# A change to a kernel

A Trainium2 kernel in Tile for eight cores. Each change is traced through the code before it is run; then its result is given, and at the end why.

## The inputs

From the reference program:

~~~python
kernel_name = 'mk_adj_resnorm_d2_adj_256_554312'
~~~

The reference program's inputs, by name, type and shape, before any split over the cores:

~~~text
x: bfloat16 [128, 128, 256]
adj: bfloat16 [128, 128, 128]
L0_gnn_W_t: bfloat16 [256, 256]
L0_gnn_b_t: bfloat16 [256]
L0_gnn_W_h: bfloat16 [256, 256]
L0_gnn_theta: bfloat16 [256, 256]
L1_gnn_w_se: bfloat16 [3, 256]
L1_gnn_b_se: bfloat16 [3]
L1_gnn_conv1_w: bfloat16 [256, 256, 1]
L1_gnn_bn1_g: bfloat16 [256]
L1_gnn_bn1_b: bfloat16 [256]
L1_gnn_bn1_m: bfloat16 [256]
L1_gnn_bn1_v: bfloat16 [256]
L1_gnn_conv2_w: bfloat16 [256, 256, 17]
L1_gnn_bn2_g: bfloat16 [256]
L1_gnn_bn2_b: bfloat16 [256]
L1_gnn_bn2_m: bfloat16 [256]
L1_gnn_bn2_v: bfloat16 [256]
L1_gnn_w_msg: bfloat16 [256, 256]
L1_gnn_b_msg: bfloat16 [256]
L1_gnn_w_ih: bfloat16 [768, 512]
L1_gnn_b_ih: bfloat16 [768]
L1_gnn_w_hh: bfloat16 [768, 256]
L1_gnn_b_hh: bfloat16 [768]
~~~

## The kernel

This version passes the check below.

~~~python
from types import SimpleNamespace
import concourse.bass as bass
from concourse import mybir
from concourse.libnrt import PhysicalAddress, logical_to_physical_core_id
from concourse.masks import make_identity
from concourse.replica_groups import get_dma_mask_from_physical
BF = mybir.dt.bfloat16
F32 = mybir.dt.float32
ACT = mybir.ActivationFunctionType
ALU = mybir.AluOpType
AX = mybir.AxisListType
PSB = {"A": 3, "X": 1, "Y": 1, "Z": 1, "B": 2}
G = 4
NG = 4
DEL = 0.25
EPS = 1e-5
def input_shard_spec():
    ax = ("core_a", "core_b", "hbm")
    return {
        "x": (ax, None, None), "adj": (ax, None, None),
        "L1_gnn_conv2_w": (None, "hbm", None),
        "L1_gnn_w_ih": (ax, None), "L1_gnn_w_hh": (ax, None),
    }
def kernel(tc, ins, outs):
    nc = tc.nc
    V, S, P, T, SY = nc.vector, nc.scalar, nc.gpsimd, nc.tensor, nc.sync
    out = outs[0][:, :, :]
    I = {k: v[tuple(slice(None) for _ in v.shape)] for k, v in ins.items()}
    with (
        tc.sbuf_pool(name="const", bufs=1) as cp,
        tc.sbuf_pool(name="work", bufs=2) as wp,
        tc.sbuf_pool(name="small", bufs=3) as sp,
        tc.psum_pool(name="ps", bufs=1) as pp,
    ):
        def psf(name="pf", tag="A"):
            return pp.tile([128, 512], F32, tag=tag, name=name, bufs=PSB[tag])
        def psb(name="pb", tag="A"):
            return pp.tile([128, 1024], BF, tag=tag, name=name, bufs=PSB[tag])
        nat = tc.sbuf_pool(name="nat", bufs=1)
        np_ = nat.__enter__()
        RW = cp.tile([128, 8, 1088], BF, name="RW")
        SW = cp.tile([128, 8, 1280], BF, name="SW")
        W16 = cp.tile([128, 2, 256], BF, name="W16")
        GWr = np_.tile([128, 8, 576], BF, name="GWr")
        GW = cp.tile([128, 6, 768], BF, name="GW")
        land = [nc.dram_tensor(f"land{g}", [7, 128, G * 256], BF)[:, :, :] for g in range(NG - 1)]
        lands = [cp.tile([128, 7, 2, 256], BF, name=f"lands{h}") for h in range(2)]
        spid = S.partition_id()
        vpid = V.partition_id()
        xg, ag = [], []
        for g in range(NG):
            xg.append(cp.tile([128, G, 256], BF, name=f"x{g}"))
            ag.append(cp.tile([128, G, 128], BF, name=f"adj{g}"))
        def load_group(g, q=SY):
            q.dma_start(out=xg[g][:], in_=I["x"][g * G:(g + 1) * G].rearrange("b n d -> n b d"))
            q.dma_start(out=ag[g][:], in_=I["adj"][g * G:(g + 1) * G].rearrange("b n m -> n b m"))
        w2n = np_.tile([128, 2, 128 * 17], BF, name="w2n")
        thWh = cp.tile([128, 2, 512], BF, name="thWh")
        Wt = cp.tile([128, 2, 256], BF, name="Wt")
        gwn = np_.tile([96, 768], BF, name="gwn")
        w1n = np_.tile([128, 2, 256], BF, name="w1n")
        wmn = np_.tile([128, 2, 256], BF, name="wmn")
        wsn = np_.tile([128, 256], BF, name="wsn")
        btr = cp.tile([128, 256], BF, name="btr")
        ones0 = cp.tile([128, 128], BF, name="ones0")
        onec = cp.tile([128, 1], BF, name="onec")
        negdel = cp.tile([128, 1], BF, name="negdel")
        halfneg = cp.tile([128, 16], F32, name="halfneg")
        ident = cp.tile([128, 128], BF, name="ident")
        bse = cp.tile([3, 1], BF, name="bse")
        vec = {}
        def loadvec(q, nm, n):
            t = cp.tile([128, n], BF, name="v_" + nm)
            q.dma_start(out=t[:], in_=I["L1_gnn_" + nm].rearrange("(j p) -> p j", p=128))
            vec[nm] = t
        V.memset(btr[:], 0.0)
        V.memset(onec[:], 1.0)
        V.memset(ones0[:], 0.0)
        V.memset(ones0[0:1, :], 1.0)
        V.memset(negdel[:], -DEL)
        posdel = cp.tile([128, 1], F32, name="posdel")
        V.memset(posdel[:], DEL)
        V.memset(wsn[:], 0.0)
        V.memset(halfneg[:], -0.5)
        make_identity(nc, ident[:])
        SY.dma_start(out=xg[0][:], in_=I["x"][0:G].rearrange("b n d -> n b d"))
        S.dma_start(out=ag[0][:], in_=I["adj"][0:G].rearrange("b n m -> n b m"))
        SY.dma_start(out=thWh[:, :, 0:256], in_=I["L0_gnn_theta"].rearrange("(k p) e -> p k e", p=128))
        S.dma_start(out=thWh[:, :, 256:512], in_=I["L0_gnn_W_h"].rearrange("(k p) e -> p k e", p=128))
        SY.dma_start(out=wmn[:], in_=I["L1_gnn_w_msg"].rearrange("(j p) c -> p j c", p=128))
        for nm in ("bn1_v", "bn1_g", "bn1_m", "bn1_b"):
            loadvec(P, nm, 2)
        loadvec(P, "b_hh", 6)
        loadvec(SY, "b_msg", 2)
        SY.dma_start(out=Wt[:], in_=I["L0_gnn_W_t"].rearrange("(k p) e -> p k e", p=128))
        SY.dma_start(out=w2n[:, 0], in_=I["L1_gnn_conv2_w"][0:128].rearrange("o c t -> o (c t)"))
        SY.dma_start(out=btr[0:1, :], in_=I["L0_gnn_b_t"].unsqueeze(0))
        SY.dma_start(out=wsn[0:3, :], in_=I["L1_gnn_w_se"])
        SY.dma_start(out=bse[:], in_=I["L1_gnn_b_se"].unsqueeze(1))
        SY.dma_start(out=w2n[:, 1], in_=I["L1_gnn_conv2_w"][128:256].rearrange("o c t -> o (c t)"))
        load_group(1)
        SY.dma_start(out=w1n[:], in_=I["L1_gnn_conv1_w"].rearrange("(j p) c t -> p j (c t)", p=128))
        SY.dma_start(out=gwn[:, 0:512], in_=I["L1_gnn_w_ih"][:, :])
        SY.dma_start(out=gwn[:, 512:768], in_=I["L1_gnn_w_hh"][:, :])
        for nm in ("bn2_v", "bn2_g", "bn2_m", "bn2_b"):
            loadvec(SY, nm, 2)
        loadvec(SY, "b_ih", 6)
        def rsqrt(dst, src, n):
            P.tensor_tensor(out=dst, in0=src, in1=halfneg[:, 0:n], op=ALU.pow)
        cc_ctx = tc.collective(replica_groups=[list(range(8))], shared_outs=[RW[:], SW[:], GWr[:], lands[0][:], lands[1][:]] + land, sems=4 + NG)
        cc = cc_ctx.__enter__()
        SL = "R p f -> S p R f"
        phs, Ut, UT1, UT2 = [], [], [], []
        for i in range(2):
            t = cp.tile([128, 2, G, 4, 38], BF, name=f"ph{i}")
            V.memset(t[:].rearrange("p k b f n -> p (k b f) n")[:, :, 0:2], 0.0)
            V.memset(t[:].rearrange("p k b f n -> p (k b f) n")[:, :, 34:38], 0.0)
            phs.append(t)
            t = cp.tile([128, G, 128], BF, name=f"Ut{i}")
            V.memset(t[:], 0.0)
            V.memset(t[:, :, 5:7], 1.0)
            V.memset(t[:, :, 35:37], 1.0)
            Ut.append(t)
            t = cp.tile([128, 512], BF, name=f"UT1{i}")
            V.memset(t[:], 0.0)
            UT1.append(t)
            t = cp.tile([128, 512], BF, name=f"UT2{i}")
            V.memset(t[:], 0.0)
            UT2.append(t)
        K = tc.keep_in_program_order
        w2r = np_.tile([128, 2, 5, 128], BF, name="w2r")
        why = "the index is below 8, so its half is below 4"
        vtap = nc.s_assert_within(vpid >> 1, 0, 3, skip_runtime_bounds_check_because=why) * 4
        scol = nc.s_assert_within(spid >> 1, 0, 3, skip_runtime_bounds_check_because=why) * 64
        def pick_taps(ob):
            wv = w2n[:].rearrange("p k (c t) -> p k t c", t=17)
            V.tensor_copy(out=w2r[:, ob, 0:4], in_=wv[:, ob, bass.ds(vtap, 4)])
            V.tensor_copy(out=w2r[:, ob, 4], in_=wv[:, ob, 16])
        def share_raw():
            rw = np_.tile([128, 1088], BF, name="rw")
            pt, p16 = psb("w2p"), psb("w16")
            for ob in range(2):
                for t in range(4):
                    T.transpose(pt[:, t * 256 + ob * 128:t * 256 + (ob + 1) * 128], w2r[:, ob, t], ident[:])
                T.transpose(p16[:, ob * 128:(ob + 1) * 128], w2r[:, ob, 4], ident[:])
            S.copy(out=rw[:, 0:1024], in_=pt[:])
            S.copy(out=rw[:, 1024:1088], in_=p16[:, bass.ds(scol, 64)])
            return cc.remote_dma_broadcast_einops(RW[:], rw[:], remote_sem=cc.sems[0], repeat=SL)
        def share_sums():
            sw = np_.tile([128, 1280], BF, name="sw")
            for i, qs in enumerate((((0, 2), (1, 3)), ((0, 1), (2, 3)), ((0, 1, 2, 3),))):
                pq = psf("sums", "XYZ"[i])
                for q, taps in enumerate(qs):
                    for ob in range(2):
                        for t in taps:
                            T.matmul(pq[:, q * 256 + ob * 128:q * 256 + (ob + 1) * 128], lhsT=w2r[:, ob, t], rhs=ident[:], start=t == taps[0], stop=t == taps[-1])
                n = len(qs) * 256
                S.copy(out=sw[:, i * 512:i * 512 + n], in_=pq[:, 0:n])
            cc.remote_dma_broadcast_einops(SW[:], sw[:], remote_sem=cc.sems[1], repeat=SL)
        def share_gru():
            pt = psb("gwp", "B")
            for k in range(6):
                K(T.transpose(pt[:, k * 96:(k + 1) * 96], gwn[:, k * 128:(k + 1) * 128], ident[0:96, 0:96]))
            gw = np_.tile([128, 576], BF, name="gw")
            K(S.copy(out=gw[:], in_=pt[:, 0:576]))
            cc.remote_dma_broadcast_einops(GWr[:], gw[:], remote_sem=cc.sems[2], repeat=SL)
        def share_wait(inc):
            cc.wait_inc(cc.sems[0], inc, acquire=[RW[:]], expected_ns=6500)
            cc.wait_inc(cc.sems[1], inc, acquire=[SW[:]], expected_ns=7000)
            cc.wait_inc(cc.sems[2], inc, acquire=[GWr[:]], expected_ns=7000)
        def merge_tap16():
            K(S.copy(out=W16[:].rearrange("p k (v o) -> p k v o", v=4),
                   in_=RW[:, :, 1024:1088].rearrange("p (v k) o -> p k v o", k=2)))
        def merge_weights():
            for k in range(6):
                K(P.tensor_copy(out=GW[:, k].rearrange("p (r o) -> p r o", r=8), in_=GWr[:, :, k * 96:(k + 1) * 96]))
        def rawW(t, kb, ob):
            if t == 16:
                return W16[:, kb, ob * 128:(ob + 1) * 128]
            o = (t % 4) * 256 + ob * 128
            return RW[:, (t // 4) * 2 + kb, o:o + 128]
        def sumW(q, v, kb, ob):
            if v == 4:
                return rawW(16, kb, ob)
            return SW[:, 2 * v + kb, q * 256 + ob * 128:q * 256 + (ob + 1) * 128]
        def gruW(k, j):
            return GW[:, k, j * 128:(j + 1) * 128]
        sc, bb = {}, {}
        b1 = cp.tile([128, 2], F32, name="b1")
        b2 = cp.tile([128, 2], F32, name="b2")
        w1T = cp.tile([128, 2, 256], BF, name="w1T")
        wmT = cp.tile([128, 2, 256], BF, name="wmT")
        wsT = cp.tile([128, 2, 128], BF, name="wsT")
        def bn_consts(k):
            ve = cp.tile([128, 2], F32, name="ve" + k)
            K(P.tensor_scalar(out=ve[:], in0=vec[f"bn{k}_v"][:], scalar1=EPS, scalar2=None, op0=ALU.add))
            rs = cp.tile([128, 2], F32, name="rs" + k)
            rsqrt(rs[:], ve[:], 2)
            sc[k] = cp.tile([128, 2], F32, name="sc" + k)
            P.tensor_tensor(out=sc[k][:], in0=rs[:], in1=vec[f"bn{k}_g"][:], op=ALU.mult)
            t1 = cp.tile([128, 2], F32, name="t1" + k)
            P.tensor_tensor(out=t1[:], in0=sc[k][:], in1=vec[f"bn{k}_m"][:], op=ALU.mult)
            bb[k] = cp.tile([128, 2], F32, name="bb" + k)
            P.tensor_tensor(out=bb[k][:], in0=vec[f"bn{k}_b"][:], in1=t1[:], op=ALU.subtract)
        def fold_biases():
            def fold_bias(w, bias_ap, n, e):
                npart = w.shape[0]
                sm = sp.tile([npart, n], F32, tag="fsm", name="fsm")
                be = sp.tile([npart, n], F32, tag="fbe", name="fbe")
                be2 = sp.tile([npart, n], F32, tag="fbe2", name="fbe2")
                e.tensor_reduce(out=sm[:], in_=w, axis=AX.X, op=ALU.add)
                e.tensor_scalar(out=be[:], in0=sm[:], scalar1=-DEL, scalar2=None, op0=ALU.mult)
                e.tensor_tensor(out=be2[:], in0=be[:], in1=bias_ap, op=ALU.add)
                for q in range(n):
                    e.tensor_scalar(out=be[:, q:q + 1], in0=be2[:, q:q + 1], scalar1=1.0 / (256 * DEL), scalar2=None, op0=ALU.mult)
                    e.tensor_scalar(out=w[:, q], in0=w[:, q], scalar1=be[:, q:q + 1], scalar2=None, op0=ALU.add)
            return (lambda: fold_bias(wmn[:], vec["b_msg"][:], 2, V)), (lambda: fold_bias(wsn[0:3].unsqueeze(1), bse[:], 1, V))
        def transposes(srcs, dst_flat, tag="B"):
            pt = psb("wtp", tag)
            for q, s_ in enumerate(srcs):
                T.transpose(pt[:, q * 128:(q + 1) * 128], s_, ident[:])
            S.copy(out=dst_flat, in_=pt[:, 0:len(srcs) * 128])
        def conv1_weights():
            transposes([w1n[:, ob, kb * 128:(kb + 1) * 128] for kb in range(2) for ob in range(2)],
                       w1T[:].rearrange("p k o -> p (k o)"))
            pw = psf("w1s", "Z")
            for ob in range(2):
                for kb in range(2):
                    T.matmul(pw[:, ob:ob + 1], lhsT=w1T[:, kb, ob * 128:(ob + 1) * 128], rhs=negdel[:], start=kb == 0, stop=kb == 1)
            return pw
        def conv1_bias(pw):
            V.tensor_tensor(out=b1[:], in0=pw[:, 0:2], in1=sc["1"][:], op=ALU.mult)
            V.tensor_tensor(out=b1[:], in0=b1[:], in1=bb["1"][:], op=ALU.add)
        def conv2_bias():
            bn_consts("2")
            P.tensor_scalar(out=b2[:], in0=bb["2"][:], scalar1=DEL, scalar2=None, op0=ALU.subtract)
        def msg_weights():
            transposes([wmn[:, ob, kb * 128:(kb + 1) * 128] for kb in range(2) for ob in range(2)],
                       wmT[:].rearrange("p k o -> p (k o)"))
            transposes([wsn[:, kb * 128:(kb + 1) * 128] for kb in range(2)], wsT[:].rearrange("p k o -> p (k o)"))
        brz = cp.tile([128, 4], F32, name="brz")
        bhn = cp.tile([128, 2], F32, name="bhn")
        hbhn = cp.tile([128, 2], F32, name="hbhn")
        bin_ = cp.tile([128, 2], F32, name="bin")
        def gru_bias():
            pw = psf("hhs", "B")
            for j in range(6):
                for kb in range(2):
                    T.matmul(pw[:, j:j + 1], lhsT=gruW(4 + kb, j), rhs=negdel[:], start=kb == 0, stop=kb == 1)
            bs_ = sp.tile([128, 6], F32, tag="bsum", name="bsum")
            V.tensor_tensor(out=bs_[:], in0=pw[:, 0:6], in1=vec["b_hh"][:], op=ALU.add)
            V.tensor_copy(out=bhn[:], in_=bs_[:, 4:6])
            V.tensor_scalar(out=hbhn[:], in0=bs_[:, 4:6], scalar1=0.5, scalar2=None, op0=ALU.mult)
            K(V.tensor_copy(out=bin_[:], in_=vec["b_ih"][:, 4:6]))
            V.tensor_tensor(out=brz[:], in0=bs_[:, 0:4], in1=vec["b_ih"][:, 0:4], op=ALU.add)
            V.tensor_scalar(out=brz[:], in0=brz[:], scalar1=0.5, scalar2=None, op0=ALU.mult)
        def norm_coeffs(mv, eps):
            rs = sp.tile([128, G], F32, tag="rs", name="rs")
            ve = sp.tile([128, G], F32, tag="ve", name="ve")
            V.tensor_scalar(out=ve[:], in0=mv[:, :, 1], scalar1=eps, scalar2=None, op0=ALU.add)
            rsqrt(rs[:], ve[:], G)
            nb = sp.tile([128, G], F32, tag="nb", name="nb")
            V.scalar_tensor_tensor(out=nb[:], in0=mv[:, :, 0], scalar=-1.0, in1=rs[:], op0=ALU.mult, op1=ALU.mult)
            return rs, nb
        def stageL0(g):
            start = g < 2
            x, a = xg[g], ag[g]
            fl = lambda t: t[:].rearrange("p b d -> p (b d)")
            xT = wp.tile([128, 2, 512], BF, tag="xT", name="xT")
            aT = wp.tile([128, 512], BF, tag="aT", name="aT", bufs=4)
            dege = sp.tile([128, G], F32, tag="dege", name="dege")
            nrm = sp.tile([128, G], F32, tag="nrm", name="nrm")
            fs = wp.tile([128, G, 256], BF, tag="fs", name="fs")
            het = wp.tile([128, G, 256], BF, tag="het", name="het")
            tg = wp.tile([128, G, 256], BF, tag="tg", name="tg")
            gate = wp.tile([128, G, 256], BF, tag="gate", name="gate")
            s1 = wp.tile([128, G, 256], BF, tag="s1", name="s1")
            h2 = lambda t, h: t[:, 2 * h:2 * h + 2].rearrange("p b d -> p (b d)")
            m = SimpleNamespace(x=x, aT=aT, het=het, gate=gate, s1=s1)
            def turn_x():
                pt = psb("xTp", "B")
                for kb in range(2):
                    for b in range(G):
                        T.transpose(pt[:, kb * 512 + b * 128:kb * 512 + (b + 1) * 128], x[:, b, kb * 128:(kb + 1) * 128], ident[:])
                S.copy(out=xT[:].rearrange("p k n -> p (k n)"), in_=pt[:])
            def turn_a():
                pt = psb("aTp", "B")
                for b in range(G):
                    T.transpose(pt[:, b * 128:(b + 1) * 128], a[:, b], ident[:])
                S.copy(out=aT[:], in_=pt[:, 0:512])
            def degrees():
                if start:
                    deg = sp.tile([128, G], F32, tag="degs", name="degs")
                    V.tensor_reduce(out=deg[:], in_=a[:], axis=AX.X, op=ALU.add)
                    src = deg[:]
                else:
                    pdeg = psf("deg", "B")
                    for b in range(G):
                        T.matmul(pdeg[:, b:b + 1], lhsT=aT[:, b * 128:(b + 1) * 128], rhs=onec[:], start=True, stop=True)
                    src = pdeg[:, 0:G]
                V.tensor_scalar(out=dege[:], in0=src, scalar1=1e-6, scalar2=None, op0=ALU.add)
            def norms():
                rsqrt(nrm[:], dege[:], G)
            def theta_wh(b, het_on_v=False):
                pf = psf("fh")
                for kb in range(2):
                    T.matmul(pf[:], lhsT=xT[:, kb, b * 128:(b + 1) * 128], rhs=thWh[:, kb], start=kb == 0, stop=kb == 1)
                S.activation(out=fs[:, b], in_=pf[:, 0:256], func=ACT.Copy, scale=nrm[:, b:b + 1])
                if het_on_v:
                    V.tensor_copy(out=het[:, b], in_=pf[:, 256:512])
                else:
                    S.copy(out=het[:, b], in_=pf[:, 256:512])
            def gates(h):
                pg = psf("gate", "XY"[h] if start else "A")
                for q in range(2):
                    b = 2 * h + q
                    dst = pg[:, q * 256:(q + 1) * 256]
                    for kb in range(2):
                        T.matmul(dst, lhsT=xT[:, kb, b * 128:(b + 1) * 128], rhs=Wt[:, kb], start=kb == 0, stop=False)
                    T.matmul(dst, lhsT=ones0[:], rhs=btr[:], start=False, stop=True)
                S.activation(out=h2(tg, h), in_=pg[:], func=ACT.Tanh, scale=0.5)
            def gate_half(h):
                V.tensor_scalar(out=h2(gate, h), in0=h2(tg, h), scalar1=0.5, scalar2=0.5, op0=ALU.mult, op1=ALU.add)
            def fhom(h):
                ph = psf("fhom", "Z" if start and h == 0 else "A")
                for q in range(2):
                    b = 2 * h + q
                    T.matmul(ph[:, q * 256:(q + 1) * 256], lhsT=aT[:, b * 128:(b + 1) * 128], rhs=fs[:, b], start=True, stop=True)
                return ph
            def mix(h, ph, qs=(0, 1)):
                for q in qs:
                    b = 2 * h + q
                    V.scalar_tensor_tensor(out=s1[:, b], in0=ph[:, q * 256:(q + 1) * 256], scalar=nrm[:, b:b + 1], in1=het[:, b], op0=ALU.mult, op1=ALU.subtract)
            def front():
                turn_x()
                turn_a()
                degrees()
                norms()
                for b in range(G):
                    theta_wh(b)
                gates(0)
                gates(1)
                V.tensor_scalar(out=fl(gate), in0=fl(tg), scalar1=0.5, scalar2=0.5, op0=ALU.mult, op1=ALU.add)
                for h in range(2):
                    mix(h, fhom(h))
            m.turn_x, m.turn_a, m.degrees, m.norms, m.theta_wh, m.gates, m.gate_half = turn_x, turn_a, degrees, norms, theta_wh, gates, gate_half
            m.fhom, m.mix, m.front = fhom, mix, front
            return m
        def stageL0b(g, m):
            x, aT, het, gate, s1 = m.x, m.aT, m.het, m.gate, m.s1
            h2 = lambda t, h: t[:, 2 * h:2 * h + 2].rearrange("p b d -> p (b d)")
            u1 = wp.tile([128, G, 256], BF, tag="tg", name="u1")
            o = wp.tile([128, G, 256], BF, tag="o", name="o")
            om = wp.tile([128, G, 256], BF, tag="gate", name="om")
            ee = wp.tile([128, G, 256], BF, tag="het", name="ee")
            rl = wp.tile([128, G, 256], BF, tag="s1", name="rl")
            qq = wp.tile([128, G, 256], BF, tag="tg", name="qq")
            yy = wp.tile([128, G, 256], BF, tag="fs", name="yy")
            x1 = wp.tile([128, G, 256], BF, tag="x1", name="x1")
            mv = sp.tile([128, G, 2], F32, tag="mv", name="mv")
            rs = sp.tile([128, G], F32, tag="rs", name="rs")
            x1T = wp.tile([128, 2, 512], BF, tag="x1T", name="x1T", bufs=4)
            n = SimpleNamespace()
            def elu_a(h):
                V.tensor_tensor(out=h2(u1, h), in0=h2(gate, h), in1=h2(s1, h), op=ALU.mult)
            def elu_b(h):
                V.tensor_tensor(out=h2(o, h), in0=h2(u1, h), in1=h2(het, h), op=ALU.add)
            def elu_c(h):
                V.tensor_scalar(out=h2(om, h), in0=h2(o, h), scalar1=0.0, scalar2=None, op0=ALU.min)
                S.activation(out=h2(ee, h), in_=h2(om, h), func=ACT.Exp)
                V.tensor_scalar(out=h2(rl, h), in0=h2(o, h), scalar1=0.0, scalar2=None, op0=ALU.max)
            def elu(h):
                elu_a(h)
                elu_b(h)
                elu_c(h)
            def residual(h, eng=P):
                eng.tensor_tensor(out=h2(qq, h), in0=h2(rl, h), in1=h2(x, h), op=ALU.add)
            def stats(h):
                V.tensor_tensor(out=h2(yy, h), in0=h2(ee, h), in1=h2(qq, h), op=ALU.add)
                sts = [sp.tile([128, 6], F32, tag="st", name="st") for _ in range(2)]
                for q in range(2):
                    V.bn_stats(out=sts[q][:], in_=yy[:, 2 * h + q])
                for q in range(2):
                    V.bn_aggr(out=mv[:, 2 * h + q], in_=sts[q][:])
                ve = sp.tile([128, 2], F32, tag="ve", name="ve")
                V.tensor_scalar(out=ve[:], in0=mv[:, 2 * h:2 * h + 2, 1], scalar1=EPS, scalar2=None, op0=ALU.add)
                return ve
            def rstd(h, ve):
                rsqrt(rs[:, 2 * h:2 * h + 2], ve[:], 2)
            def apply(h):
                for q in range(2):
                    b = 2 * h + q
                    V.tensor_scalar(out=x1[:, b], in0=yy[:, b], scalar1=mv[:, b, 0:1], scalar2=rs[:, b:b + 1], op0=ALU.subtract, op1=ALU.mult)
            pt = []
            def turn(h):
                if not pt:
                    pt.append(psb("x1Tp", "B" if g < 2 else "A"))
                for kb in range(2):
                    for b in (2 * h, 2 * h + 1):
                        T.transpose(pt[0][:, kb * 512 + b * 128:kb * 512 + (b + 1) * 128], x1[:, b, kb * 128:(kb + 1) * 128], ident[:])
            def out_half(h):
                S.activation(out=x1T[:, :, h * 256:(h + 1) * 256], in_=pt[0][:].rearrange("p (k n) -> p k n", k=2)[:, :, h * 256:(h + 1) * 256],
                             func=ACT.Identity, bias=posdel[:])
            def back():
                for h in range(2):
                    elu(h)
                    residual(h)
                    rstd(h, stats(h))
                    apply(h)
                for h in range(2):
                    turn(h)
                S.activation(out=x1T[:].rearrange("p k n -> p (k n)"), in_=pt[0][:], func=ACT.Identity, bias=posdel[:])
                return x1T, aT
            n.elu_a, n.elu_b, n.elu_c = elu_a, elu_b, elu_c
            n.elu, n.residual, n.stats, n.rstd, n.apply, n.turn, n.out_half, n.back, n.res = elu, residual, stats, rstd, apply, turn, out_half, back, (x1T, aT)
            return n
        def stageL1(g, x1T, aT):
            ph = phs[g % 2]
            pv = ph[:].rearrange("p k b f n -> p (k b) f n")
            U = Ut[g % 2]
            U1, U2 = UT1[g % 2], UT2[g % 2]
            LV = wp.tile([128, 8, 8, 36], BF, tag="LV", name="LV")
            Ae = wp.tile([128, 512], BF, tag="Ae", name="Ae")
            A = wp.tile([128, 512], BF, tag="A", name="A")
            msg = wp.tile([128, G, 256], BF, tag="msg", name="msg")
            xnT = wp.tile([128, 2, 512], BF, tag="xnT", name="xnT", bufs=3)
            D1 = wp.tile([128, 8, 38], BF, tag="D1", name="D1")
            D3 = wp.tile([128, 8, 38], BF, tag="D3", name="D3")
            m = SimpleNamespace(res=(ph, LV, x1T, xnT))
            def conv1():
                for ob in range(2):
                    pc = psf("c1")
                    for kb in range(2):
                        T.matmul(pc[:], lhsT=w1T[:, kb, ob * 128:(ob + 1) * 128], rhs=x1T[:, kb], start=kb == 0, stop=kb == 1)
                    S.activation(out=ph[:, ob, :, :, 2:34].rearrange("p b f k -> p b k f"), in_=pc[:].rearrange("p (b k f) -> p b k f", b=G, f=4),
                                 func=ACT.Relu, bias=b1[:, ob:ob + 1], scale=sc["1"][:, ob:ob + 1])
            def sequences():
                q_ = lambda f, s_=0, n=36: pv[:, :, f, s_:s_ + n]
                sub = lambda o_, a_, b_, e=V: e.tensor_tensor(out=o_, in0=a_, in1=b_, op=ALU.subtract)
                sub(LV[:, 6], q_(0, 1), q_(3), P)
                sub(LV[:, 1], q_(2), q_(3))
                sub(D1[:], q_(0, 0, 38), q_(1, 0, 38))
                sub(D3[:], q_(2, 0, 38), q_(1, 0, 38), P)
                sub(LV[:, 3], q_(1), q_(3))
                sub(LV[:, 4], q_(1, 1), q_(3))
                sub(LV[:, 0], D1[:, :, 0:36], LV[:, 1])
                sub(LV[:, 2], D1[:, :, 1:37], LV[:, 1])
                sub(LV[:, 5], D3[:, :, 0:36], LV[:, 6])
                sub(LV[:, 7], D3[:, :, 1:37], LV[:, 6])
            def coords():
                ps_ = psf("s")
                for b in range(G):
                    for kb in range(2):
                        T.matmul(ps_[:, b * 4:b * 4 + 3], lhsT=x1T[:, kb, b * 128:(b + 1) * 128], rhs=wsT[:, kb, 0:3], start=kb == 0, stop=kb == 1)
                V.tensor_copy(out=U[:, :, 0:3], in_=ps_[:, 0:16].rearrange("p (b k) -> p b k", k=4)[:, :, 0:3])
                P.tensor_scalar(out=U[:, :, 32:35], in0=U[:, :, 0:3], scalar1=2.0, scalar2=None, op0=ALU.mult)
                sq3 = sp.tile([128, G, 3], F32, tag="sq3", name="sq3")
                P.tensor_tensor(out=sq3[:], in0=U[:, :, 0:3], in1=U[:, :, 0:3], op=ALU.mult)
                nsq = sp.tile([128, G], F32, tag="nsq", name="nsq")
                V.tensor_reduce(out=nsq[:], in_=sq3[:], axis=AX.X, op=ALU.add, negate=True)
                P.tensor_copy(out=U[:, :, 3:4], in_=nsq[:].unsqueeze(2))
                P.tensor_tensor(out=U[:, :, 4:5], in0=nsq[:].unsqueeze(2), in1=U[:, :, 3:4], op=ALU.subtract)
                P.tensor_copy(out=U[:, :, 37:39], in_=U[:, :, 3:5])
            def turn_u():
                pt = psb("Up")
                for b in range(G):
                    T.transpose(pt[:, b * 128:(b + 1) * 128], U[:, b], ident[:])
                S.copy(out=U1[0:7, :], in_=pt[0:7, 0:512])
                S.copy(out=U2[0:7, :], in_=pt[32:39, 0:512])
            def dist():
                pd = psf("dist")
                for b in range(G):
                    bs = slice(b * 128, (b + 1) * 128)
                    T.matmul(pd[:, bs], lhsT=U1[:, bs], rhs=U2[:, bs], start=True, stop=True)
                S.activation(out=Ae[:], in_=pd[:], func=ACT.Exp)
                V.tensor_tensor(out=A[:], in0=Ae[:], in1=aT[:], op=ALU.mult)
            def messages():
                for h in range(2):
                    pm = psf("msg")
                    for q in range(2):
                        b = 2 * h + q
                        for kb in range(2):
                            T.matmul(pm[:, q * 256:(q + 1) * 256], lhsT=x1T[:, kb, b * 128:(b + 1) * 128], rhs=wmT[:, kb], start=kb == 0, stop=kb == 1)
                    S.activation(out=msg[:, 2 * h:2 * h + 2].rearrange("p b d -> p (b d)"), in_=pm[:], func=ACT.Relu)
            def gather():
                for ob in range(2):
                    pn = psf("nmp")
                    for b in range(G):
                        bs = slice(b * 128, (b + 1) * 128)
                        T.matmul(pn[:, bs], lhsT=msg[:, b, ob * 128:(ob + 1) * 128], rhs=A[:, bs], start=True, stop=True)
                    S.copy(out=xnT[:, ob], in_=pn[:])
            def all_():
                conv1()
                sequences()
                coords()
                turn_u()
                dist()
                messages()
                gather()
                return m.res
            m.conv1, m.sequences, m.coords, m.turn_u, m.dist, m.messages, m.gather, m.all = conv1, sequences, coords, turn_u, dist, messages, gather, all_
            return m
        def stageB(g, ph, LV, x1T, xnT):
            pv = ph[:].rearrange("p k b f n -> p (k b) f n")
            seq = {q: LV[:, q] for q in range(8)}
            seq[8] = pv[:, :, 3, 0:36]
            raw = lambda j, n: [(lambda kb, ob, t=4 * v + j: rawW(t, kb, ob)) for v in range(n)]
            sm = lambda q, n: [(lambda kb, ob, v=v: sumW(q, v, kb, ob)) for v in range(n)]
            def product(dst, taps, s_, ob):
                n = 2 * len(taps)
                i = 0
                for v, w in enumerate(taps):
                    for kb in range(2):
                        T.matmul(dst.rearrange("p (b r) -> p b r", b=G), lhsT=w(kb, ob), rhs=seq[s_][:, kb * G:(kb + 1) * G, v:v + 32],
                                 start=i == 0, stop=i == n - 1)
                        i += 1
            xcT = wb.tile([128, 2, 512], BF, tag="xcT", name="xcT")
            for ob in range(2):
                s2, bo = sc["2"][:, ob:ob + 1], b2[:, ob:ob + 1]
                X, Y, Z = psf("X", "X"), psf("Y", "Y"), psf("Z", "Z")
                qs = lambda t, q: t[:, q * 128:(q + 1) * 128]
                if g == 0:
                    product(qs(X, 0), raw(0, 5), 0, ob)
                    product(qs(X, 1), raw(1, 4), 5, ob)
                    product(qs(X, 2), raw(2, 4), 2, ob)
                    product(qs(X, 3), raw(3, 4), 7, ob)
                product(qs(Z, 0), sm(4, 5), 8, ob)
                product(qs(Y, 0), sm(0, 5), 1, ob)
                product(qs(Y, 1), sm(1, 4), 6, ob)
                product(qs(Y, 2), sm(2, 5), 3, ob)
                product(qs(Y, 3), sm(3, 4), 4, ob)
                Zs = wb.tile([128, 128], F32, tag="Zs", name="Zs")
                S.activation(out=Zs[:], in_=Z[:, 0:128], func=ACT.Identity, scale=s2, bias=bo)
                M = wb.tile([128, 2, 128], BF, tag="M", name="M")
                S.activation(out=M[:].rearrange("p c n -> p (c n)"), in_=Y[:, 256:512], func=ACT.Copy, scale=s2)
                Gs = wb.tile([128, 2, 128], BF, tag="Gs", name="Gs")
                V.scalar_tensor_tensor(out=Gs[:], in0=Y[:, 0:256].rearrange("p (a n) -> p a n", a=2), scalar=s2,
                                       in1=Zs[:].unsqueeze(1).broadcast_to([128, 2, 128]), op0=ALU.mult, op1=ALU.add)
                H = wb.tile([128, 2, 2, 128], BF, tag="H", name="H")
                V.tensor_tensor(out=H[:], in0=Gs[:].unsqueeze(1).broadcast_to([128, 2, 2, 128]),
                                in1=M[:].unsqueeze(2).broadcast_to([128, 2, 2, 128]), op=ALU.add)
                H2 = wb.tile([128, 4, G, 32], BF, tag="H2", name="H2")
                (P if g < NG - 1 else V).tensor_tensor(out=H2[:], in0=H[:].rearrange("p c a (b r) -> p (c a) b r", b=G),
                                in1=x1T[:, ob].rearrange("p (b r f) -> p f b r", b=G, f=4), op=ALU.add)
                if g:
                    product(qs(X, 0), raw(0, 5), 0, ob)
                    product(qs(X, 1), raw(1, 4), 5, ob)
                    product(qs(X, 2), raw(2, 4), 2, ob)
                    product(qs(X, 3), raw(3, 4), 7, ob)
                Rr = wb.tile([128, 512], BF, tag="Rr", name="Rr")
                V.scalar_tensor_tensor(out=Rr[:], in0=X[:], scalar=s2, in1=H2[:].rearrange("p f b r -> p (f b r)"), op0=ALU.mult, op1=ALU.add)
                S.activation(out=xcT[:, ob].rearrange("p (b r f) -> p f b r", b=G, f=4), in_=Rr[:].rearrange("p (f b r) -> p f b r", f=4, b=G), func=ACT.Relu)
            if g == NG - 1:
                last_gru(g, x1T, xnT, xcT)
                return
            trz = wb.tile([128, 4, 512], BF, tag="trz", name="trz", bufs=1)
            kxs = [(2, xnT, 0), (3, xnT, 1), (4, x1T, 0), (5, x1T, 1), (0, xcT, 0), (1, xcT, 1)]
            for ob in range(4):
                pr = psf("rz", "B")
                for i, (k, m, mk) in enumerate(kxs):
                    T.matmul(pr[:], lhsT=gruW(k, ob), rhs=m[:, mk], start=i == 0, stop=i == 5)
                S.activation(out=trz[:, ob], in_=pr[:], func=ACT.Tanh, scale=0.5, bias=brz[:, ob:ob + 1])
            rz = wb.tile([128, 4, 512], BF, tag="rzg", name="rzg")
            for q in range(2):
                V.tensor_scalar(out=rz[:, 2 * q:2 * q + 2], in0=trz[:, 2 * q:2 * q + 2], scalar1=0.5 - 0.25 * q, scalar2=0.5 + 0.25 * q, op0=ALU.mult, op1=ALU.add)
            y2 = wb.tile([128, 2, 512], BF, tag="y2", name="y2")
            for ob in range(2):
                pgh = psf("ghn", "B")
                for kb in range(2):
                    T.matmul(pgh[:], lhsT=gruW(4 + kb, 4 + ob), rhs=x1T[:, kb], start=kb == 0, stop=kb == 1)
                pgi = psf("gin", "B")
                ki = [(2, xnT, 0), (3, xnT, 1), (0, xcT, 0), (1, xcT, 1)]
                for i, (k, m, mk) in enumerate(ki):
                    T.matmul(pgi[:], lhsT=gruW(k, 4 + ob), rhs=m[:, mk], start=i == 0, stop=i == 3)
                u = wb.tile([128, 512], BF, tag="gu", name="gu")
                V.scalar_tensor_tensor(out=u[:], in0=pgh[:], scalar=bhn[:, ob:ob + 1], in1=rz[:, ob], op0=ALU.add, op1=ALU.mult)
                v = wb.tile([128, 512], BF, tag="gv", name="gv")
                V.tensor_tensor(out=v[:], in0=pgi[:], in1=u[:], op=ALU.add)
                n_ = wb.tile([128, 512], BF, tag="gn", name="gn")
                S.activation(out=n_[:], in_=v[:], func=ACT.Tanh, bias=bin_[:, ob:ob + 1])
                nD = wb.tile([128, 512], BF, tag="gu", name="nD")
                V.tensor_scalar(out=nD[:], in0=n_[:], scalar1=DEL, scalar2=None, op0=ALU.add)
                d_ = wb.tile([128, 512], BF, tag="gd", name="gd")
                V.tensor_tensor(out=d_[:], in0=x1T[:, ob], in1=nD[:], op=ALU.subtract)
                p_ = wb.tile([128, 512], BF, tag="gv", name="gp")
                P.tensor_tensor(out=p_[:], in0=rz[:, 2 + ob], in1=d_[:], op=ALU.mult)
                V.tensor_tensor(out=y2[:, ob], in0=p_[:], in1=nD[:], op=ALU.add)
            py = psb("yT", "B")
            for b in range(G):
                for kb in range(2):
                    T.transpose(py[:, b * 256 + kb * 128:b * 256 + (kb + 1) * 128], y2[:, kb, b * 128:(b + 1) * 128], ident[:])
            mv = sp.tile([128, G, 2], F32, tag="mv", name="mv")
            for b in range(G):
                st = sp.tile([128, 6], F32, tag="st", name="st")
                V.bn_stats(out=st[:], in_=py[:, b * 256:(b + 1) * 256])
                V.bn_aggr(out=mv[:, b], in_=st[:])
            rs, nb = norm_coeffs(mv, 0.25 * EPS)
            ot = wb.tile([128, G * 256], BF, tag="ot", name="ot")
            for b in range(G):
                S.activation(out=ot[:, b * 256:(b + 1) * 256], in_=py[:, b * 256:(b + 1) * 256], func=ACT.Identity, scale=rs[:, b:b + 1], bias=nb[:, b:b + 1])
            ov = out.rearrange("(r g b) n d -> g r n b d", r=8, g=NG)[g]
            to_rank0(ot[:], [land[g][r] for r in range(7)], land[g], cc.sems[3 + g], [
                (ov[0], ot[:].rearrange("n (b d) -> n b d", b=G))] + [
                (ov[1:8, :, b], land[g][:, :, b * 256:(b + 1) * 256]) for b in range(G)])
        def to_rank0(src, slots, land_ap, sem, stores):
            eng = mybir.EngineType
            for arm in tc.SwitchCoreId([eng.Pool, eng.SP]):
                r = arm.logical % 8
                first = arm.logical - r
                phys = [logical_to_physical_core_id(first + i, arm.node_id_4, trn_type="TRN2") for i in range(8)]
                masks = [get_dma_mask_from_physical(p, phys[0]) for p in phys]
                if r:
                    pa = PhysicalAddress.from_phys(phys[0], node_id=arm.node_id_4)
                    cc.remote_dma(slots[r - 1], src, remote_sem=sem, pid=pa.pnc, routing_id=pa.rid, dma_engine_mask=masks[r])
                else:
                    SY.dma_start(out=stores[0][0], in_=stores[0][1])
                    cc.wait_inc(sem, sum(bin(m).count("1") for m in masks[1:]), acquire=[land_ap])
                    for dst, from_ in stores[1:]:
                        SY.dma_start(out=dst, in_=from_)
        def last_gru(g, x1T, xnT, xcT):
            kxs = [(4, x1T, 0), (5, x1T, 1), (2, xnT, 0), (3, xnT, 1), (0, xcT, 0), (1, xcT, 1)]
            kgi = [(2, xnT, 0), (3, xnT, 1), (0, xcT, 0), (1, xcT, 1)]
            kgh = [(4, x1T, 0), (5, x1T, 1)]
            tags = (dict(R="A", Z="A", GH="B", GI="B"), dict(R="A", Z="X", GH="Z", GI="B"))
            obs = lambda ob: slice(ob * 256, (ob + 1) * 256)
            x1m = wb.tile([128, 2, 512], BF, tag="trz", name="x1m", bufs=1)
            V.tensor_scalar(out=x1m[:], in0=x1T[:], scalar1=DEL, scalar2=None, op0=ALU.subtract)
            for h in range(2):
                hs = slice(h * 256, (h + 1) * 256)
                def acc(tag, j0, ks):
                    p = psf("g" + tag, tags[h][tag])
                    for ob in range(2):
                        for i, (k, m, mk) in enumerate(ks):
                            T.matmul(p[:, obs(ob)], lhsT=gruW(k, j0 + ob), rhs=m[:, mk, hs], start=i == 0, stop=i == len(ks) - 1)
                    return p
                pgh = acc("GH", 4, kgh)
                pr = acc("R", 0, kxs)
                pgi = acc("GI", 4, kgi)
                pz = acc("Z", 2, kxs)
                t_ = wb.tile([128, 2, 512], BF, tag="rzg", name="lt")
                rz = wb.tile([128, 512], BF, tag="Rr", name="lrz")
                ghb = wb.tile([128, 512], BF, tag="H", name="lgh")
                n_ = wb.tile([128, 512], BF, tag="gn", name="ln")
                u = wb.tile([128, 512], BF, tag="gu", name="lu")
                v = wb.tile([128, 512], BF, tag="gv", name="lv")
                d_ = wb.tile([128, 2, 256], BF, tag="gd", name="ld")
                p_ = wb.tile([128, 512], BF, tag="gv", name="lp")
                y2 = wb.tile([128, 2, 256], BF, tag="y2", name="ly")
                for ob in range(2):
                    S.activation(out=ghb[:, obs(ob)], in_=pgh[:, obs(ob)], func=ACT.Identity, scale=0.5, bias=hbhn[:, ob:ob + 1])
                for ob in range(2):
                    S.activation(out=t_[:, 0, obs(ob)], in_=pr[:, obs(ob)], func=ACT.Tanh, scale=0.5, bias=brz[:, ob:ob + 1])
                V.scalar_tensor_tensor(out=u[:], in0=t_[:, 0], scalar=1.0, in1=ghb[:], op0=ALU.add, op1=ALU.mult)
                V.tensor_tensor(out=v[:], in0=pgi[:], in1=u[:], op=ALU.add)
                for ob in range(2):
                    S.activation(out=n_[:, obs(ob)], in_=v[:, obs(ob)], func=ACT.Tanh, bias=bin_[:, ob:ob + 1])
                for ob in range(2):
                    S.activation(out=t_[:, 1, obs(ob)], in_=pz[:, obs(ob)], func=ACT.Tanh, scale=0.5, bias=brz[:, 2 + ob:3 + ob])
                V.tensor_scalar(out=rz[:], in0=t_[:, 1], scalar1=0.25, scalar2=0.75, op0=ALU.mult, op1=ALU.add)
                V.tensor_tensor(out=d_[:], in0=x1m[:, :, hs], in1=n_[:].rearrange("p (k n) -> p k n", k=2), op=ALU.subtract)
                V.tensor_tensor(out=p_[:], in0=rz[:], in1=d_[:].rearrange("p k n -> p (k n)"), op=ALU.mult)
                V.tensor_tensor(out=y2[:].rearrange("p k n -> p (k n)"), in0=p_[:], in1=n_[:], op=ALU.add)
                py = psb("lyT", "Y")
                mv = sp.tile([128, 2, 2], F32, tag="lmv", name="lmv")
                for b in range(2):
                    for kb in range(2):
                        T.transpose(py[:, b * 256 + kb * 128:b * 256 + (kb + 1) * 128], y2[:, kb, b * 128:(b + 1) * 128], ident[:])
                    st = sp.tile([128, 6], F32, tag="st", name="st")
                    V.bn_stats(out=st[:], in_=py[:, b * 256:(b + 1) * 256])
                    V.bn_aggr(out=mv[:, b], in_=st[:])
                ve = sp.tile([128, 2], F32, tag="lve", name="lve")
                V.tensor_scalar(out=ve[:], in0=mv[:, :, 1], scalar1=0.25 * EPS, scalar2=None, op0=ALU.add)
                rs = sp.tile([128, 2], F32, tag="lrs", name="lrs")
                rsqrt(rs[:], ve[:], 2)
                ot = wb.tile([128, 2, 256], BF, tag="lot", name="lot")
                for b in range(2):
                    V.tensor_scalar(out=ot[:, b], in0=py[:, b * 256:(b + 1) * 256], scalar1=mv[:, b, 0:1], scalar2=rs[:, b:b + 1], op0=ALU.subtract, op1=ALU.mult)
                ov = out.rearrange("(r g h b) n d -> g h b n r d", r=8, g=NG, h=2)[g, h]
                to_rank0(ot[:].rearrange("p b d -> p (b d)"), [lands[h][:, r].rearrange("p b d -> p (b d)") for r in range(7)],
                         lands[h][:], cc.sems[2 + NG + h],
                         [(ov[:, :, 0].rearrange("b n d -> n b d"), ot[:])] + [(ov[b][:, 1:8], lands[h][:, :, b]) for b in range(2)])
        b = {}
        et = mybir.EngineType
        with tc.manual_schedule(engines={et.PE, et.Activation, et.DVE, et.Pool}):
            warm = cp.tile([128, 512], BF, name="warm")
            V.memset(warm[:], 0.0)
            pw = psf("warm", "Z")
            for _ in range(6):
                T.matmul(pw[:], lhsT=warm[:, 0:128], rhs=warm[:], start=True, stop=True)
            f0, f1 = stageL0(0), stageL0(1)
            fold_msg, fold_se = fold_biases()
            f0.turn_x()
            f0.degrees()
            f0.norms()
            bn_consts("1")
            f0.turn_a()
            fold_msg()
            f0.theta_wh(0, True)
            f0.theta_wh(1, True)
            pick_taps(0)
            f0.theta_wh(2, True)
            f0.theta_wh(3, True)
            f0.gates(0)
            f0.gates(1)
            p0 = f0.fhom(0)
            p1 = f0.fhom(1)
            k0 = stageL0b(0, f0)
            f0.gate_half(0)
            f0.mix(0, p0)
            pick_taps(1)
            inc = share_raw()
            f1.turn_x()
            k0.elu_a(0)
            f0.gate_half(1)
            k0.elu_b(0)
            f0.mix(1, p1, (0,))
            k0.elu_c(0)
            k0.residual(0)
            f0.mix(1, p1, (1,))
            share_sums()
            f1.degrees()
            f1.norms()
            k0.elu_a(1)
            fold_se()
            k0.elu_b(1)
            k0.elu_c(1)
            f1.turn_a()
            v0 = k0.stats(0)
            k0.rstd(0, v0)
            k0.residual(1, V)
            pw = conv1_weights()
            msg_weights()
            v1 = k0.stats(1)
            k0.rstd(1, v1)
            conv2_bias()
            f1.theta_wh(0)
            f1.theta_wh(1)
            k0.apply(0)
            k0.turn(0)
            k0.out_half(0)
            conv1_bias(pw)
            k0.apply(1)
            k0.turn(1)
            k0.out_half(1)
            l0 = stageL1(0, *k0.res)
            l0.conv1()
            l0.coords()
            l0.sequences()
            f1.theta_wh(2)
            f1.theta_wh(3)
            f1.gates(0)
            f1.gates(1)
            load_group(2, S)
            share_gru()
            share_wait(inc)
            l0.turn_u()
            q0 = f1.fhom(0)
            q1 = f1.fhom(1)
            f1.gate_half(0)
            f1.mix(0, q0)
            l0.dist()
            l0.messages()
            k1 = stageL0b(1, f1)
            k1.elu_a(0)
            f1.gate_half(1)
            k1.elu_b(0)
            f1.mix(1, q1)
            k1.elu_c(0)
            k1.residual(0)
            merge_tap16()
            l0.gather()
            b[0] = l0.res
            k1.elu_a(1)
            k1.elu_b(1)
            k1.elu_c(1)
            k1.residual(1)
            load_group(3, S)
            v0 = k1.stats(0)
            k1.rstd(0, v0)
            v1 = k1.stats(1)
            k1.rstd(1, v1)
            k1.apply(0)
            k1.turn(0)
            k1.out_half(0)
            k1.apply(1)
            k1.turn(1)
            k1.out_half(1)
        a = {1: k1.res}
        merge_weights()
        gru_bias()
        a[2] = stageL0(2)
        a[2].front()
        nat.__exit__(None, None, None)
        wbp = tc.sbuf_pool(name="workb", bufs=2)
        wb = wbp.__enter__()
        for g in range(NG):
            if g + 1 < NG:
                b[g + 1] = stageL1(g + 1, *a.pop(g + 1)).all()
            if g + 3 < NG:
                a[g + 3] = stageL0(g + 3)
                a[g + 3].front()
            if g + 2 < NG:
                a[g + 2] = stageL0b(g + 2, a[g + 2]).back()
            stageB(g, *b.pop(g))
        cc_ctx.__exit__(None, None, None)
        wbp.__exit__(None, None, None)
~~~

## The check

Each version is built for the chip and then run in the instruction-level simulator with its race detector on. The run must end, and the outputs must be finite and agree with the reference within bounds. A version can fail by a data race, a semaphore race, a deadlock, NaN or inf, wrong values, a read of memory that it has not written, or a refusal by the build. The simulator fills memory that was never written with NaN and refuses most reads of bytes that still belong to an earlier tile. Tile gives a tile its slot at its first write; tiles of one tag take their slots in the order in which the code first writes them, while other ready work may be reordered; a deadlock over slots is found when the kernel is built.

## Change 1, to the kernel above

~~~diff
--- before.py
+++ after.py
@@ -67,17 +67,25 @@
         negdel = cp.tile([128, 1], BF, name="negdel")
         halfneg = cp.tile([128, 16], F32, name="halfneg")
         ident = cp.tile([128, 128], BF, name="ident")
-        bse = cp.tile([3, 1], BF, name="bse")
         vec = {}
         def loadvec(q, nm, n):
             t = cp.tile([128, n], BF, name="v_" + nm)
             q.dma_start(out=t[:], in_=I["L1_gnn_" + nm].rearrange("(j p) -> p j", p=128))
             vec[nm] = t
+        warm = cp.tile([128, 512], BF, name="warm")
+        V.memset(warm[:], 0.0)
         V.memset(btr[:], 0.0)
         V.memset(onec[:], 1.0)
         V.memset(ones0[:], 0.0)
         V.memset(ones0[0:1, :], 1.0)
         V.memset(negdel[:], -DEL)
+        bsr = cp.tile([128, 3], BF, name="bsr")
+        V.memset(bsr[:], 0.0)
+        mean = cp.tile([128, 128], BF, name="mean")
+        V.memset(mean[:], -1.0 / 256)
+        unit = cp.tile([128, 128], BF, name="unit")
+        V.memset(unit[:], 0.0)
+        V.memset(unit[0:1, :], 1.0 / (256 * DEL))
         posdel = cp.tile([128, 1], F32, name="posdel")
         V.memset(posdel[:], DEL)
         V.memset(wsn[:], 0.0)
@@ -96,7 +104,7 @@
         SY.dma_start(out=w2n[:, 0], in_=I["L1_gnn_conv2_w"][0:128].rearrange("o c t -> o (c t)"))
         SY.dma_start(out=btr[0:1, :], in_=I["L0_gnn_b_t"].unsqueeze(0))
         SY.dma_start(out=wsn[0:3, :], in_=I["L1_gnn_w_se"])
-        SY.dma_start(out=bse[:], in_=I["L1_gnn_b_se"].unsqueeze(1))
+        SY.dma_start(out=bsr[0:1, :], in_=I["L1_gnn_b_se"].unsqueeze(0))
         SY.dma_start(out=w2n[:, 1], in_=I["L1_gnn_conv2_w"][128:256].rearrange("o c t -> o (c t)"))
         load_group(1)
         SY.dma_start(out=w1n[:], in_=I["L1_gnn_conv1_w"].rearrange("(j p) c t -> p j (c t)", p=128))
@@ -173,7 +181,7 @@
                    in_=RW[:, :, 1024:1088].rearrange("p (v k) o -> p k v o", k=2)))
         def merge_weights():
             for k in range(6):
-                K(P.tensor_copy(out=GW[:, k].rearrange("p (r o) -> p r o", r=8), in_=GWr[:, :, k * 96:(k + 1) * 96]))
+                K(V.tensor_copy(out=GW[:, k].rearrange("p (r o) -> p r o", r=8), in_=GWr[:, :, k * 96:(k + 1) * 96]))
         def rawW(t, kb, ob):
             if t == 16:
                 return W16[:, kb, ob * 128:(ob + 1) * 128]
@@ -214,7 +222,7 @@
                 for q in range(n):
                     e.tensor_scalar(out=be[:, q:q + 1], in0=be2[:, q:q + 1], scalar1=1.0 / (256 * DEL), scalar2=None, op0=ALU.mult)
                     e.tensor_scalar(out=w[:, q], in0=w[:, q], scalar1=be[:, q:q + 1], scalar2=None, op0=ALU.add)
-            return (lambda: fold_bias(wmn[:], vec["b_msg"][:], 2, V)), (lambda: fold_bias(wsn[0:3].unsqueeze(1), bse[:], 1, V))
+            return lambda: fold_bias(wmn[:], vec["b_msg"][:], 2, V)
         def transposes(srcs, dst_flat, tag="B"):
             pt = psb("wtp", tag)
             for q, s_ in enumerate(srcs):
@@ -238,6 +246,11 @@
             transposes([wmn[:, ob, kb * 128:(kb + 1) * 128] for kb in range(2) for ob in range(2)],
                        wmT[:].rearrange("p k o -> p (k o)"))
             transposes([wsn[:, kb * 128:(kb + 1) * 128] for kb in range(2)], wsT[:].rearrange("p k o -> p (k o)"))
+            pf = psf("fse", "X")
+            for kb in range(2):
+                T.matmul(pf[:, 0:3], lhsT=mean[:], rhs=wsT[:, kb, 0:3], start=kb == 0, stop=False)
+            T.matmul(pf[:, 0:3], lhsT=unit[:], rhs=bsr[:], start=False, stop=True)
+            V.tensor_tensor(out=wsT[:, :, 0:3], in0=wsT[:, :, 0:3], in1=pf[:, 0:3].unsqueeze(1).broadcast_to([128, 2, 3]), op=ALU.add)
         brz = cp.tile([128, 4], F32, name="brz")
         bhn = cp.tile([128, 2], F32, name="bhn")
         hbhn = cp.tile([128, 2], F32, name="hbhn")
@@ -289,7 +302,7 @@
                     T.transpose(pt[:, b * 128:(b + 1) * 128], a[:, b], ident[:])
                 S.copy(out=aT[:], in_=pt[:, 0:512])
             def degrees():
-                if start:
+                if g == 0:
                     deg = sp.tile([128, G], F32, tag="degs", name="degs")
                     V.tensor_reduce(out=deg[:], in_=a[:], axis=AX.X, op=ALU.add)
                     src = deg[:]
@@ -682,13 +695,11 @@
         b = {}
         et = mybir.EngineType
         with tc.manual_schedule(engines={et.PE, et.Activation, et.DVE, et.Pool}):
-            warm = cp.tile([128, 512], BF, name="warm")
-            V.memset(warm[:], 0.0)
             pw = psf("warm", "Z")
             for _ in range(6):
                 T.matmul(pw[:], lhsT=warm[:, 0:128], rhs=warm[:], start=True, stop=True)
             f0, f1 = stageL0(0), stageL0(1)
-            fold_msg, fold_se = fold_biases()
+            fold_msg = fold_biases()
             f0.turn_x()
             f0.degrees()
             f0.norms()
@@ -717,14 +728,13 @@
             k0.elu_c(0)
             k0.residual(0)
             f0.mix(1, p1, (1,))
+            k0.elu_a(1)
+            f1.turn_a()
             share_sums()
+            k0.elu_b(1)
+            k0.elu_c(1)
             f1.degrees()
             f1.norms()
-            k0.elu_a(1)
-            fold_se()
-            k0.elu_b(1)
-            k0.elu_c(1)
-            f1.turn_a()
             v0 = k0.stats(0)
             k0.rstd(0, v0)
             k0.residual(1, V)
@@ -742,24 +752,24 @@
             k0.apply(1)
             k0.turn(1)
             k0.out_half(1)
+            load_group(2, S)
             l0 = stageL1(0, *k0.res)
             l0.conv1()
             l0.coords()
+            f1.theta_wh(2)
             l0.sequences()
-            f1.theta_wh(2)
             f1.theta_wh(3)
+            l0.turn_u()
             f1.gates(0)
+            l0.dist()
             f1.gates(1)
-            load_group(2, S)
             share_gru()
             share_wait(inc)
-            l0.turn_u()
+            l0.messages()
+            f1.gate_half(0)
             q0 = f1.fhom(0)
+            f1.mix(0, q0)
             q1 = f1.fhom(1)
-            f1.gate_half(0)
-            f1.mix(0, q0)
-            l0.dist()
-            l0.messages()
             k1 = stageL0b(1, f1)
             k1.elu_a(0)
             f1.gate_half(1)
@@ -785,11 +795,11 @@
             k1.apply(1)
             k1.turn(1)
             k1.out_half(1)
+            merge_weights()
         a = {1: k1.res}
-        merge_weights()
-        gru_bias()
         a[2] = stageL0(2)
         a[2].front()
+        gru_bias()
         nat.__exit__(None, None, None)
         wbp = tc.sbuf_pool(name="workb", bufs=2)
         wb = wbp.__enter__()
~~~

### Trace

1. The diff, hunk by hunk.
   - `bse` goes. `warm` moves up with its memset. `bsr` [128,3], `mean` [128,128] and `unit` [128,128] are added in `cp`, with memsets on VectorE.
   - The `b_se` load now goes to `bsr[0:1, :]`.
   - `merge_weights` copies GWr to GW on V instead of P.
   - `fold_biases` returns one lambda.
   - `msg_weights` gains a PSUM tile `fse`, tag X, three matmuls and an in-place add on `wsT[:, :, 0:3]`.
   - `degrees` takes the PSUM path (tag B) for g = 1 also.
   - In the manual region `fold_se` goes. `f1.turn_a`, `share_sums`, `k0.elu_*`, `load_group(2, S)`, `turn_u`, `dist`, `theta_wh`, `gate_half` and `mix` change places.
   - `merge_weights` enters the manual region, and `gru_bias` follows `a[2].front()`.

2. Names. Does anything still read `bse`, `fold_se` or the old `warm`? The only reader of `bse` was the second lambda, and the diff replaces that line. `fold_msg = fold_biases()` now receives a single callable and calls it once. `warm` is defined before the six warm matmuls.

3. New constants and their writers. `V.memset(bsr[:], 0.0)` covers 128 rows. The DMA then overwrites row 0 with a [1,3] source, and Tile orders that write after the memset. `mean` is all -1/256. `unit` is zero except for row 0, which is 1/(256·0.25) = 1/64. Both values are powers of two, hence exact in bf16. All 128 contraction rows of each operand are written, so no NaN enters through an idle row.

4. Does the new fold compute what the old one did? Old: be = -0.25·Σw, plus b, times 1/64, added to each of the 256 entries of row k; that is -Σw/256 + b/64. New: `wsT[:, kb, 0:3]` holds channel kb·128+p on partition p. `mean` as lhsT sums over partitions, so kb = 0 and 1 together give -Σw/256 on every output partition. `unit` with `bsr` adds b/64. The flags run start at kb = 0, then two matmuls without start, the last with stop=True. This is one group in one bank over the same three columns, so the bits set by the first make the others accumulate. The formula agrees.

5. Operand legality of the add. in0 is SBUF bf16 [128,2,3]. in1 is PSUM [128,3] unsqueezed and broadcast to [128,2,3]. That is a single PSUM tensor input, within the Trainium skill's PSUM limit for VectorE. The output goes to SBUF in bf16. It overwrites `wsT` in place element for element, after matmuls that read `wsT`; Tile tracks that write-after-read. Does a later reader expect the folded form? `coords` reads `wsT[:, kb, 0:3]` and comes after `msg_weights` in the code, so it gets the folded values.

6. Tag X (1 slot) in code order: gates(0) of f0, sums i = 0, `fse`, gates(0) of f1, stageB. The sums tile is released by its `S.copy`, before `msg_weights`. `fse` is released by the V add, before `f1.gates(0)`. No first write of X waits for a later instruction.

7. Tags Y and Z. Y: gates(1) of f0, sums i = 1, gates(1) of f1. Z: warm, p0, sums i = 2, w1s, q0. p0 is finished by `f0.mix(0, p0)` before `share_sums`. w1s is finished at `conv1_bias(pw)`, before `f1.fhom(0)`. Clear.

8. Tag A (3 slots). When `share_raw` runs, p1, w2p and w16 fill three slots. w2p and w16 are released by the two `S.copy` calls, p1 by `f0.mix(1, p1, (1,))`. Then come f1's fh 0 and 1, c1 twice, s, fh 2, fh 3, Up, dist, msg twice, q1 and nmp twice. Each is drained in its own function, except q1, drained by the later `f1.mix(1, q1)`. No tag-A tile is first written between q1 and that mix, so there is no cycle.

9. Tag B (2 slots). f1's xTp, aTp, deg and the three wtp tiles each drain before the next function. k0's x1Tp is first written at `turn(0)` and drained at `out_half(1)`, with no B tile between. gwp drains by `S.copy`; then k1's x1Tp. Outside the region come front's xTp, aTp, deg and then hhs, all drained locally.

10. Does `degrees` for g = 1 read `aT` too early? `f1.turn_a()` is now printed before `share_sums()` and `f1.degrees()`, so its `S.copy(out=aT[:], ...)` comes first. `matmul(pdeg[:, b:b+1], lhsT=aT block, rhs=onec)` gives Σ over m of a[n,m], the same row sum. Four start=True columns share a bank: each clears bits but not data, and nothing accumulates later. The values stand.

11. Work tags with two slots. "tg": f0.tg, u1, qq, f1.tg, then k1's u1 and qq. qq needs f0.tg finished: `f0.gate_half(1)` precedes `k0.residual(0)`. f1.tg needs u1 finished: `k0.elu_b(1)` precedes `f1.gates(0)`. k1's qq needs f1.tg finished: `f1.gate_half(1)` precedes `k1.residual(0)`. "het": f1.het needs f0.het, last read in `k0.elu_b(1)`, which precedes `f1.theta_wh(0)`. "gate": f1.gate, now first written a little earlier, needs f0.gate, last read in `k0.elu_a(1)`. "s1" and "fs" follow the same pattern, with f0.s1 ending at `elu_a(1)` and f0.fs at `f0.fhom(1)`.

12. The moved stageL1 calls. `turn_u` reads U after `coords` writes it, `dist` reads U1, U2 and f0's aT, and neither touches a remote buffer. They can therefore precede `share_wait(inc)`. `load_group(2, S)` writes `xg[2]` and `ag[2]`, each a private `cp` tile with no earlier reader.

13. GWr. `merge_weights` reads it on V after `cc.wait_inc(cc.sems[2], inc, acquire=[GWr[:]], ...)`. Both sides are SBUF bf16, legal for VectorE. The send in `share_gru` comes earlier on every core, so no core awaits a peer that is stuck behind its own merge. `gru_bias` reads GW afterwards, still before `stageB(0)` uses brz, bhn or bin_. `nat.__exit__` still follows every GWr reader.

14. Space, in bytes per partition with 32-byte padding. const: 93440 of large tiles (warm included), 1056 of small ones and 512 for mean and unit (bsr replaces bse) make 95008. work: 71040. small: 1728. workb: 44032. The sum is 211808 against about 208 KiB, which leaves about 1,200. With nat (30464) instead of workb the total is smaller. It fits, with little to spare.

15. Weighing. No slot cycle, missing writer or changed formula was found. The riskiest new access is the in-place add to `wsT` from `fse`; it is closed by the code order of the transposes' `S.copy`, the three matmuls and the add, all before `coords`. The remaining doubt is the narrow SBUF margin, as the Trainium skill gives the usable size only as approximately 208 KiB. The forecast is a pass.

Verdict before the run: it passes the check (chance of passing: 87 in 100).

### Result

The version passed the check.

## Why change 1 passed

A near version deadlocked:

~~~text
concourse.bass_interp.DeadlockException: Deadlock detected!
Tile fse_480 (needed by I-481, InstMatmult from kernel.py::251) is waiting for a slot of tag 'Z' of pool 'ps' (bufs=1); all of that tag's slots are held by w1s_465.
If the tiles on a line above must be live at the same time, raise bufs= for their tag or give some of them another tag.
Core 0, ins I-482, InstMatmult from kernel.py::251 deadlocked waiting for instruction I-481, InstMatmult from kernel.py::251 to start in instruction I-482
Core 0, ins I-483, InstMatmult from kernel.py::252 deadlocked waiting for instruction I-482, InstMatmult from kernel.py::251 to start in instruction I-483
[cut]
~~~

From that version to this one:

~~~diff
--- before.py
+++ after.py
@@ -247,5 +247,5 @@
                        wmT[:].rearrange("p k o -> p (k o)"))
             transposes([wsn[:, kb * 128:(kb + 1) * 128] for kb in range(2)], wsT[:].rearrange("p k o -> p (k o)"))
-            pf = psf("fse", "Z")
+            pf = psf("fse", "X")
             for kb in range(2):
                 T.matmul(pf[:, 0:3], lhsT=mean[:], rhs=wsT[:, kb, 0:3], start=kb == 0, stop=False)
~~~

`fse` could most easily have broken by taking a one-slot tag whose holder is released only later in the code. `psf("fse", "X")` takes a slot that is already on its way to being free. X was last held by the first `sums` tile in `share_sums`, whose reader `S.copy(out=sw[:, i * 512:i * 512 + n], in_=pq[:, 0:n])` stands before `msg_weights()`. The next user, `f1.gates(0)`, stands after the add that drains `fse`.

The near version differs only in `"Z"`. There `pw = conv1_weights()` has just put `w1s` into Z, and its only reader is in `conv1_bias(pw)`, printed after `msg_weights()`. The message names exactly this: `fse_480` (needed by I-481) waits for a slot of tag 'Z' (bufs=1), held by `w1s_465`. I-482 and I-483 then wait behind it.

The rest of the cycle is likely, since the printed part of the message stops at PE instructions: under `manual_schedule`, VectorE has the `fse` add before `conv1_bias`, so the release waits for the add and the add for `fse`. The rule, from the message and the stated slot behaviour, is that a tile's first write needs a free slot of its tag.

The order transposes, `S.copy`, three matmuls, add, `coords` keeps the values right.

On a chip. No chip run of this version is shown, and a pass in the simulator leaves that open.

The trace in hindsight. Step 6 decided it: it lists the X holders in code order and finds each released before the next first write, `sums` by `S.copy` and `fse` by the V add. Step 7 supplies the contrast, that `w1s` ends only at `conv1_bias(pw)`, though it does not try `fse` in Z. One aside in step 11 is wrong for the engine that writes the tile: it has `f1.gate` first written a little earlier, which holds only against `f1.fhom(0)` and `f1.fhom(1)`, since on VectorE `f1.gate_half(0)` now follows the multiply in `l0.dist()`; the slot argument does not rest on it. The byte sums in step 14 recount to 95008, 71040, 1728, 44032 and a total of 211808, which leaves about 1,200 below about 208 KiB. The pass settles that narrow margin for this build, and that the reordered slots close when the kernel is built. Step 15 ranked the in-place add as the riskiest access, while the near run shows that the tag choice was the sharper risk.

To carry over. When a manually ordered schedule gains a PSUM tile on a tag with one slot, list that tag's holders in code order. Check that the previous holder's last reader stands before the new tile's first write, here `S.copy` for X against `conv1_bias` for Z.
